# A change to a kernel

A Trainium2 kernel in raw Bass. Each change is traced through the code before it is run; then its result is given, and at the end why.

## The inputs

From the reference program:

~~~python
kernel_name = 'mk_conv_preact_d2_conv_nchw192_1a3352'
~~~

The reference program's inputs, by name, type and shape:

~~~text
x: float32 [32, 192, 56, 56]
L0_conv_W1: float32 [256, 192]
L0_conv_b1: float32 [256]
L0_conv_Wv: float32 [256, 192]
L0_conv_bv: float32 [256]
L0_conv_W2: float32 [192, 256]
L0_conv_b2: float32 [192]
L0_conv_alpha: float32 [1]
L0_conv_beta: float32 [1]
L1_conv_qkv_w: float32 [576, 192]
L1_conv_qkv_b: float32 [576]
L1_conv_proj_w: float32 [192, 192]
L1_conv_proj_b: float32 [192]
L1_conv_bias_table: float32 [49, 6]
~~~

## The kernel

This version passes the check below. Parts that the changes do not touch are left out, as marked.

~~~python
import concourse.bass as bass
from concourse import mybir
from contextlib import ExitStack
F32 = mybir.dt.float32
ALU = mybir.AluOpType
ACT = mybir.ActivationFunctionType
AX = mybir.AxisListType
B, C, H, W = 32, 192, 56, 56
HC = C // 2
NPIX = H * W
GROUPS = 32
GC = C // GROUPS
EPS = 1e-5
HEADS0, D0 = 8, 256
FOLD = 28
POOL = 14
TR = 4
TT = FOLD // TR
TOK = TR * FOLD
HM = HEADS0 * 4
HEADS1, DH, WIN = 6, 32, 7
PAD = WIN // 2
WP = W + 2 * PAD
QB = 8
KB = QB + 2 * PAD
NK = KB * KB
NBAND = H // QB
STRIPS = NBAND + 1
HP = STRIPS * QB
KA = QB * KB
KBB = NK - KA
# ... lines 32 to 49 stand in the diff
    slots = [[] for _ in range(SLOTS)]
# ... lines 51 to 65 stand in the diff
    slots[14].append((1, "norms"))
# ... lines 67 to 75 stand in the diff
    slots[END0 + 3].append((1, "gout"))
    for n in range(16):
        slots[OUT0 + n // 2].append((1, "out0", n))
    slots[STAT1 + 1].append((1, "mean", 1))
# ... lines 80 to 92 stand in the diff
    return by if isinstance(by, str) else by[job[3]]
ORDERED = [job for jobs in JOBS for job in jobs]
BANK = {job: n % 2 for n, job in enumerate(ORDERED)}
NTH = {job: 1 + sum(j[0] == job[0] for j in ORDERED[:n]) for n, job in enumerate(ORDERED)}
NTH_BY = {job: 1 + sum(j[0] == job[0] and emptier(j) == emptier(job) for j in ORDERED[:n])
          for n, job in enumerate(ORDERED)}
def before(job, turns):
    ran = [j for j in ORDERED if j[0] in turns]
# ... lines 101 to 107 stand in the diff
            return ctx.enter_context(nc.sbuf_tensor(name, shape, dt))
        class Signal:
            def __init__(self, name, per, once=0):
                self.sem, self.per, self.once = ctx.enter_context(nc.semaphore(name)), per, once
            def at(self, img, k):
# ... lines 113 to 123 stand in the diff
        probT = sb("probT", [KA, 2, 512])
        orec = sb("orec", [128, 2, NBAND])
# ... lines 126 to 137 stand in the diff
        ones = sb("ones", [128, 1])
        psums = sb("psums", [HC, 2, 16]); ssum = sb("ssum", [HC, 2]); nmean = sb("nmean", [HC, 2])
        ssq = sb("ssq", [HC, 2 * PIECES]); veps = sb("veps", [HC, 2, 2]); osum = sb("osum", [HC, 2, 8])
        rstd = sb("rstd", [HC + 1, 2, 2]); nmr = sb("nmr", [HC + 1, 2, 2]); r196 = sb("r196", [HC, 2])
        junk = sb("junk", [HC, PIECE], mybir.dt.bfloat16)
# ... lines 143 to 151 stand in the diff
        xT = sb("xT", [TOK, 4, C + 1])
        yacc = sb("yacc", [128, C + 2])
        rcnt = sb("rcnt", [128, 2]); ys = sb("ys", [128, C + 1]); ysT = sb("ysT", [HC + 1, 2, 128])
# ... lines 155 to 161 left out
        bank = [ctx.enter_context(nc.psum_tensor(f"bank{i}", [128, 512], F32)) for i in range(8)]
        psS, psT, psO, psX = bank[0:2], bank[2:4], bank[4:6], bank[6:8]
# ... lines 164 to 170 stand in the diff
                  (qk_s[:, :, :], qk), (pt_s[:, :, :], pt),
                  (cols[0:TOK, 16:17], everywhere(alpha)), (cols[0:TOK, 17:18], everywhere(beta)),
# ... lines 173 to 179 stand in the diff
        s_init = Signal("fills_done", 0)
        s_rows = Signal("bias_rows_filled", 0)
        s_fill = Signal("mask_filled", 0)
        s_scat = Signal("bias_scattered", 0)
        s_mask = Signal("mask_loaded", 0)
        s_sbias = Signal("query_bias_scaled", 0)
# ... lines 186 to 191 stand in the diff
        s_sq = Signal("square_sums_ready", 4 * PIECES)
        s_vred = Signal("variances_ready", 2)
        s_veps = Signal("variance_eps_ready", 2)
        s_rstd = Signal("rstd_ready", 2)
        s_nmr = Signal("shift_ready", 3)
# ... lines 197 to 204 left out
        s_nd = Signal("token_norms2_copied", TT)
        s_nrt = Signal("token_norms_ready", TT)
        s_rn = Signal("token_norm_steps", 2 * TT)
        s_z = Signal("cosines_ready", TT)
        s_e = Signal("sigmoid_exp_ready", TT)
        s_chain = Signal("argmax_steps", 7 * TT)
        s_won = Signal("similarities_masked", TT)
# ... lines 212 to 219 stand in the diff
        s_tr = Signal("probabilities_transposed", STEPS)
        s_trs = Signal("probabilities_transposed_copied", STEPS)
        s_av = Signal("attention_ready", NBAND * PAIRS)
# ... lines 223 to 225 left out
        s_job = [Signal(f"side_jobs{t}_filled", count(t)) for t in range(2)]
        s_emp = {(t, e): Signal(f"side_jobs{t}_emptied_by_{e}", count(t, e), once=1) for t in range(2) for e in ("act", "dve")}
# ... lines 228 to 231 left out
        def units(d):
            b, j = divmod(d, DUOS)
            return [(b, u % NBAND, ORDER[u // NBAND]) for u in range(2 * j, min(2 * j + 2, UNITS))]
# ... lines 235 to 242 stand in the diff
            turn(B - 2, 0, (0, 1))
            turn(B - 1, 1, (0,))
        block = ctx.enter_context(nc.Block())
        @block.sync
        def _(sp):
            def load(img, n):
# ... lines 249 to 326 stand in the diff
                        if slot == at:
                            pool.wait_ge(s_veps.sem, s_veps.at(nxt, g + 1))
                            nc.gpsimd.tensor_tensor(rstd[0:HC, g, :], veps[:, g, :], nhalf[0:HC, :], ALU.pow)\
                                .then_inc(s_rstd.sem, 1)
                    if slot == 15:
                        pool.wait_ge(s_cn2.sem, s_cn2.at(nxt, 1))
                        nc.gpsimd.tensor_tensor(cnrm[:, :], cn2[:, :], halfs[:, :], ALU.pow).then_inc(s_crt.sem, 1)
# ... lines 334 to 347 stand in the diff
                for e in range(2):
# ... lines 349 to 361 left out
            def empty(img, job):
                turn, kind, b = job[0:3]
                act.wait_ge(s_job[turn].sem, s_job[turn].at(img, NTH[job]))
                ps = psX[BANK[job]]
                if kind == "qk":
                    half, p = (0, 128) if job[3] == 0 else (1, 64)
                    for e in range(2):
                        dst = qbd[0:p, b % 3, half, :, 64 * e:64 * e + 64].rearrange("p n (r c) -> p n r c", c=QB)
                        last = nc.scalar.activation(dst, ps[0:p, 0:BAND].rearrange("p (r n c) -> p n r c", n=NBAND, c=QB),
                                                    ACT.Identity, bias=SBIAS[half][e][0:p], scale=SCALE[e][0:p])
                    if half:
                        dst = rows(kpad[0:64, 1, :], WP)[:, PAD + QB * b:PAD + QB * b + QB, PAD:PAD + W]
                        last = nc.scalar.activation(dst, rows(ps[64:128, 0:BAND]), ACT.Identity, bias=KBIAS(1)[64:128], scale=1.0)
                elif kind == "o":
                    c0, n4 = (0, 4) if job[3] == 0 else (4, 3)
                    for e in range(2):
                        src = ps[0:HC, 0:128 * n4].rearrange("p (n e r c) -> p e n r c", n=n4, e=2, c=QB)[:, e]
# ... lines 379 to 385 stand in the diff
                last.then_inc(s_emp[turn, "act"].sem, 1)
            def turn(img, n, turns):
                nxt = img + 1 if 0 in turns else img
                xn = xbuf[1 - n]
                for slot in range(SLOTS):
                    if 0 in turns and slot < STEPS:
                        act.wait_ge(s_max.sem, s_max.at(img, slot + 1))
                        if slot >= 3:
                            act.wait_ge(s_tr.sem, s_tr.at(img, slot - 2))
                        for j in range(len(units(slot))):
                            last = nc.scalar.activation(prob[:, slot % 3, j, 0:NK], msc[:, slot % 2, j, :], ACT.Exp,
                                                        bias=nmx[:, slot % 2, j:j + 1], scale=-1.0)
                        last.then_inc(s_exp.sem, 1)
                    d = slot - 2
                    if 0 in turns and 0 <= d < STEPS:
                        m = 256 * len(units(d))
                        act.wait_ge(s_tr.sem, s_tr.at(img, d + 1))
                        nc.scalar.activation(probT[:, d % 2, 0:m], psT[d % 2][0:KA, 0:m], ACT.Copy).then_inc(s_trs.sem, 1)
                    for job in JOBS[slot]:
                        if job[0] in turns and emptier(job) == "act":
                            empty(nxt if job[0] else img, job)
                    if 1 not in turns:
                        continue
                    for g, at in ((0, 8), (1, STAT1 + 2)):
                        for t in range(2):
                            if slot == at + t:
                                squares(nxt, xn, g, t)
                    if (c := chunk(slot, 6)) is not None:
                        act.wait_ge(s_z.sem, s_z.at(nxt, c + 1))
                        nc.scalar.activation(ee[:, :], zz[:, :], ACT.Exp, bias=NBETA, scale=NA).then_inc(s_e.sem, 1)
            images(act, turn)
# ... lines 417 to 426 stand in the diff
            nc.vector.tensor_scalar(cols[0:TOK, 0:2], cols[0:TOK, 16:18], -1.0, None, ALU.mult).then_inc(s_neg.sem, 1)
            dve.wait_ge(s_rows.sem, 5)
            def shift(nxt, g):
                dve.wait_ge(s_rstd.sem, s_rstd.at(nxt, g + 1))
# ... lines 431 to 440 stand in the diff
                if kind == "qk":
                    b = job[2]
# ... lines 443 to 452 stand in the diff
                    b, t = job[2:]
                    pix = xb[0:HC, t, b * BAND:(b + 1) * BAND]
# ... lines 455 to 459 left out
                elif kind == "var":
                    g = job[2]
                    nc.vector.tensor_reduce(veps[:, g, :], ps[0:HC, 0:2 * PIECES].rearrange("p (t k) -> p t k", t=2),
                                            AX.X, ALU.add).then_inc(s_vred.sem, 1)
                    dve.wait_ge(s_vred.sem, s_vred.at(img, g + 1))
                    nc.vector.tensor_scalar(veps[:, g, :], veps[:, g, :], EPS, None, ALU.add).then_inc(s_veps.sem, 1)
# ... lines 466 to 469 left out
                elif kind == "norms":
                    nc.vector.tensor_copy(cn2[:, :], ps[:, 0:32]).then_inc(s_cn2.sem, 1)
                    last = nc.vector.memset(rcnt[0:1, 1:2], 0.0)
# ... lines 473 to 482 stand in the diff
                        nc.vector.tensor_copy(yacc[:, :], ps[:, 0:C + 2])
# ... lines 484 to 502 left out
            def turn(img, n, turns):
                nxt = img + 1 if 0 in turns else img
                xb, xn = xbuf[n], xbuf[1 - n]
                for slot in range(SLOTS):
# ... lines 507 to 519 left out
                    for g in finished.get(slot - 4, []) if 0 in turns else ():
                        dve.wait_ge(s_av.sem, s_av.at(img, g + 1))
                        v = psO[g % 2][:, 0:NBAND * VW].rearrange("p (n w) -> p n w", w=VW)
                        nc.vector.reciprocal(orec[:, g % 2, :], v[:, :, DH]).then_inc(s_rec.sem, 1)
                        dve.wait_ge(s_rec.sem, s_rec.at(img, g + 1))
                        pair = ORDER[g % PAIRS]
                        for e in range(2):
                            q = slice(64 * e, 64 * e + 64)
                            last = nc.vector.tensor_tensor(
                                otok[q, :, DH * pair:DH * pair + DH], v[q, :, (DH + 1) * e:(DH + 1) * e + DH],
                                orec[q, g % 2, :, None].broadcast_to([64, NBAND, DH]), ALU.mult)
# ... lines 531 to 537 stand in the diff
                        if slot == 5 + t:
# ... lines 539 to 543 left out
                    if slot == 6:
                        dve.wait_ge(s_pool.sem, s_pool.at(nxt, 2))
                        nc.vector.tensor_reduce(ssum[:, :], psums[:, :, :], AX.X, ALU.add).then_inc(s_sum.sem, 1)
                    if slot == 12:
                        shift(nxt, 0)
                        nc.vector.tensor_scalar(r196[:, :], rstd[0:HC, 0, :], 1.0 / (POOL * POOL), None, ALU.mult)\
                            .then_inc(s_nmr.sem, 1)
# ... lines 551 to 574 left out
                    if (c := chunk(slot, 0)) is not None:
                        for t in range(2):
                            for fh in range(2):
                                src = rows(xn[:, t, :])[:, FOLD * fh + TR * c:FOLD * fh + TR * c + TR, :]
                                dst = xtok[:, c % 2, t, 2 * TOK * fh:2 * TOK * fh + 2 * TOK]
                                last = nc.vector.tensor_scalar(dst.rearrange("p (f r c) -> p f r c", f=2, r=TR),
                                                               src.rearrange("p r (f c) -> p f r c", f=2),
# ... lines 582 to 587 stand in the diff
                        dve.wait_ge(s_rn.sem, s_rn.at(nxt, 2 * c + 1))
                        nc.vector.reciprocal(mx[:, :], rm[:, :]).then_inc(s_rn.sem, 1)
                        dve.wait_ge(s_rn.sem, s_rn.at(nxt, 2 * c + 2))
                        nc.vector.tensor_tensor(by4(zz), nd[:, 32:160].rearrange("p (n m) -> p n m", m=4),
                                                mx[:, :, None].broadcast_to([TOK, 32, 4]), ALU.mult).then_inc(s_z.sem, 1)
                    if (c := chunk(slot, 7)) is not None:
                        k = 7 * c
                        top = mx[:, :, None].broadcast_to([TOK, 32, 4])
                        dve.wait_ge(s_e.sem, s_e.at(nxt, c + 1))
                        nc.vector.tensor_scalar(key[:, :], ee[:, :], 1.0, None, ALU.add).then_inc(s_chain.sem, 1)
# ... lines 598 to 611 left out
                        nc.vector.tensor_tensor(won[:, :], sim[:, :], key[:, :], ALU.mult).then_inc(s_won.sem, 1)
                    if slot == END0:
                        dve.wait_ge(s_emp[1, "dve"].sem, s_emp[1, "dve"].at(nxt, NTH_BY[1, "sums", TT - 1]))
                        nc.vector.tensor_scalar(rcnt[:, 0:1], yacc[:, C + 1:C + 2], 1.0, None, ALU.add).then_inc(s_rc.sem, 1)
                        dve.wait_ge(s_rc.sem, s_rc.at(nxt, 1))
                        nc.vector.reciprocal(rcnt[:, 0:1], rcnt[:, 0:1]).then_inc(s_rc.sem, 1)
                        dve.wait_ge(s_rc.sem, s_rc.at(nxt, 2))
                        nc.vector.tensor_scalar(ys[:, :], yacc[:, 0:C + 1], rcnt[:, 0:1], None, ALU.mult).then_inc(s_ys.sem, 1)
                    if slot == STAT1:
                        dve.wait_ge(s_emp[1, "dve"].sem, s_emp[1, "dve"].at(nxt, NTH_BY[1, "out0", 15]))
                        nc.vector.tensor_reduce(ssum[:, :], osum[:, :, :], AX.X, ALU.add).then_inc(s_sum.sem, 1)
                    if slot == STAT1 + 6:
                        shift(nxt, 1)
# ... lines 625 to 636 stand in the diff
                pe.wait_ge(s.sem, s.at(nxt if job[0] else img, NTH_BY[job]))
            def fill(img, nxt, job, turns):
                turn, kind = job[0:2]
                own = nxt if turn else img
# ... lines 641 to 644 left out
                if kind == "qk":
# ... lines 646 to 659 stand in the diff
                    c0, n4 = (0, 4) if job[3] == 0 else (4, 3)
                    pe.wait_ge(s_on.sem, s_on.at(own, PAIRS * (b + 1)))
# ... lines 662 to 668 left out
                elif kind == "mean":
                    pe.wait_ge(s_sum.sem, s_sum.at(own, job[2] + 1))
                    last = mm(ps[0:HC, 0:2], g_s[:, :], ssum[:, :], start=True, stop=True)
                elif kind == "var":
                    pe.wait_ge(s_sq.sem, s_sq.at(own, 2 * PIECES * (job[2] + 1)))
                    last = mm(ps[0:HC, 0:2 * PIECES], g_s[:, :], ssq[:, :], start=True, stop=True)
                elif kind == "centres":
# ... lines 676 to 682 stand in the diff
                elif kind == "norms":
                    pe.wait_ge(s_csq.sem, s_csq.at(own, 1))
                    last = mm(ps[:, 0:32], hsum_s[:, :], csq[:, :], start=True, stop=True)
                elif kind == "pixels":
                    pe.wait_ge(s_cbd.sem, s_cbd.at(own, 1))
                    for t in range(2):
                        for m in range(2):
# ... lines 690 to 699 stand in the diff
                    for k in range(2):
# ... lines 701 to 717 stand in the diff
                    wait_emptied(img, nxt, (1, "tok", c, 1))
                    if c == 0:
                        wait_emptied(img, nxt, (1, "centres"))
# ... lines 721 to 749 left out
                last.then_inc(s_job[turn].sem, 1)
            def turn(img, n, turns):
                nxt = img + 1 if 0 in turns else img
                for slot in range(SLOTS):
                    todo = [job for job in JOBS[slot] if job[0] in turns]
                    if 0 in turns and slot < STEPS:
                        if slot == 0:
                            for e in ("act", "dve"):
                                pe.wait_ge(s_emp[0, e].sem, s_emp[0, e].at(img, 0))
                                pe.wait_ge(s_emp[1, e].sem, s_emp[1, e].at(img, count(1, e)))
                        elif slot % DUOS == 0:
                            b = slot // DUOS
# ... lines 762 to 769 stand in the diff
                            half, p0 = pair // 2, 64 * (pair % 2)
                            keys = rows(kpad[p0:p0 + 64, half, :], WP)[:, QB * b:QB * b + KB, QB * c:QB * c + KB]
# ... lines 772 to 786 left out
                    for job in todo[1:2]:
                        fill(img, nxt, job, turns)
# ... lines 789 to 794 stand in the diff
                                pe.wait_ge(s_on.sem, s_on.at(img, g - 1))
                            for k, p in enumerate((KA, KBB)):
# ... lines 797 to 799 left out
                            if c == NBAND - 1:
                                last.then_inc(s_av.sem, 1)
# ... lines 802 to 804 left out
def kernel(x, L0_conv_W1, L0_conv_b1, L0_conv_Wv, L0_conv_bv, L0_conv_W2, L0_conv_b2, L0_conv_alpha, L0_conv_beta,
# ... lines 806 to 814 left out
    W1, W2, Wv, qkv, proj = (np.asarray(a) for a in (L0_conv_W1, L0_conv_W2, L0_conv_Wv, L1_conv_qkv_w, L1_conv_proj_w))
# ... lines 816 to 818 left out
    f = np.float32
    p = np.arange(128)
# ... lines 821 to 827 stand in the diff
    R, Cc = rc // 4, rc % 4
    fold, cen = 2 * (R // 2) + Cc // 2, 2 * (R % 2) + Cc % 2
    fsel = ((fold[:, None] == (fhm // 32)[None, :]) & (cen[:, None] == (fhm % 4)[None, :])).astype(f)
    cmask = ((p[:, None] // 32) == (np.arange(16) // 4)[None, :]).astype(f)
    tie = np.broadcast_to(np.array([4, 3, 2, 1], f), (TOK, 4))
    qscale = np.stack([((p // 32) % 2 == e).astype(f) * f(DH ** -0.5) for e in range(2)], 1)
    arrays = {
# ... lines 835 to 838 left out
        "alpha": np.asarray(L0_conv_alpha).reshape(1, 1), "beta": np.asarray(L0_conv_beta).reshape(1, 1),
# ... lines 840 to 846 stand in the diff
    ins = {}
    arrays = {f"in_{k}": np.ascontiguousarray(v) for k, v in arrays.items()}
    for k, v in arrays.items():
# ... lines 850 to 855 stand in the diff
~~~

## The check

Each version is built for the chip and then run in the instruction-level simulator with its race detector on. The run must end, and the outputs must be finite and agree with the reference within bounds. A version can fail by a data race, a semaphore race, a deadlock, NaN or inf, wrong values, a read of memory that it has not written, or a refusal by the build. The simulator fills memory that was never written with NaN and refuses most reads of bytes that still belong to an earlier tile. The race detector takes semaphore waits and drains, with what follows from them, as order. Queue order serves between TensorE's matmuls and transposes, except in the row-tile case below; on another engine it does not order a compute instruction's write after an earlier compute instruction's read, whatever the distance. It also counts as data races, when nothing orders them, two engines on one PSUM bank and 32-partition quadrant, reads included; two matmuls from different row tiles of one tiling mode into one bank and quadrant; and two Pool instructions in which different Q7 cores both read or both write the same 16 partitions, the cores being counted from each operand's start partition. A wait on an engine's compute instruction covers its earlier compute instructions. Most reads of SBUF or PSUM bytes last written under another tensor's name are refused, padding included.

## Change 1, to the kernel above

~~~diff
--- before.py
+++ after.py
@@ -32,18 +32,20 @@
 PAIRS = HEADS1 // 2
 VW = 2 * DH + 1
 BAND = QB * W
+VSTORES = 2
+VLOADS = QB
 NEG = -1.0e30
 UNITS = NBAND * PAIRS
 ORDER = (0, 2, 1)
 DUOS = (UNITS + 1) // 2
 STEPS = NBAND * DUOS
-PERIOD = 6
-CHUNK0 = 15
+PERIOD = 5
+CHUNK0 = 17
 END0 = CHUNK0 + PERIOD * (TT - 1) + 9
 OUT0 = END0 + 4
 STAT1 = OUT0 + 8
-HEAD1 = STAT1 + 7
-SLOTS = HEAD1 + 8
+HEAD1 = 77
+SLOTS = 83
 PIECES = 4
 PIECE = NPIX // PIECES
 def schedule():
@@ -51,15 +53,14 @@
     for b in range(NBAND):
         s = DUOS * b
         if b + 2 < NBAND:
-            slots[s + 1] += [(0, "qk", b + 2, 0), (0, "qk", b + 2, 1)]
-            slots[s + 2] += [(0, "qk", b + 2, 2)]
-        if b + 2 < STRIPS:
-            for n, at in enumerate((4, 6, 7, 9)):
-                slots[s + at].append((0, "v", b + 2, n))
-        slots[s + 16].append((0, "o", b, 0))
-        slots[s + 17].append((0, "o", b, 1))
-        for half in range(2):
-            slots[s + 19].append((0, "proj", b, half))
+            slots[s + 1].append((0, "qk", b + 2, 0))
+            slots[s + 2].append((0, "qk", b + 2, 1))
+            slots[s + 3].append((0, "qk", b + 2, 2))
+            for n in range(2):
+                slots[s + 4 + n].append((0, "v", b + 2, n))
+        for n in range(2):
+            slots[s + 15 + (b < NBAND - 1) * n].append((0, "o", b, n))
+            slots[s + 16 + (b < NBAND - 1) * (1 + n)].append((0, "proj", b, n))
     slots[7].append((1, "mean", 0))
     slots[10].append((1, "var", 0))
     slots[13].append((1, "centres"))
@@ -67,9 +68,9 @@
     slots[17].append((1, "pixels"))
     for n in reversed(range(TT)):
         c = CHUNK0 + PERIOD * n
-        slots[c + 1] += [(1, "feat", n, 0), (1, "feat", n, 1)]
-        slots[c + 2] += [(1, "tok", n, 0), (1, "tok", n, 1)]
-        slots[c + 3].append((1, "dots", n))
+        for f in range(4):
+            slots[c + 1 + f // 2].append((1, "feat", n, f))
+        slots[c + 4] += [(1, "tok", n, 0), (1, "tok", n, 1)]
         slots[c + 8].insert(0, (1, "sums", n))
     slots[END0 + 1].append((1, "sumsT"))
     slots[END0 + 2].append((1, "agg"))
@@ -80,13 +81,13 @@
     slots[STAT1 + 4].append((1, "var", 1))
     for b in range(2):
         for k in range(3):
-            slots[HEAD1 + b].append((1, "qk", b, k))
-        for n in range(4):
-            slots[HEAD1 + 2 + 2 * b + n // 2].append((1, "v", b, n))
+            slots[HEAD1 + 2 * b].append((1, "qk", b, k))
+        for n in range(2):
+            slots[HEAD1 + 2 * b + 1].append((1, "v", b, n))
     return slots
 JOBS = schedule()
 BY = {"qk": ("act", "dve", "act"), "v": "dve", "o": "act", "proj": "dve", "mean": "dve", "var": "dve",
-      "centres": "dve", "norms": "dve", "pixels": "dve", "feat": "act", "tok": "act", "dots": "dve",
+      "centres": "dve", "norms": "dve", "pixels": "dve", "feat": "act", "tok": "act",
       "sums": "dve", "sumsT": "dve", "agg": "dve", "gout": "dve", "out0": "dve"}
 def emptier(job):
     by = BY[job[1]]
@@ -101,7 +102,7 @@
     had = [j for j in ran[:ran.index(job)] if BANK[j] == BANK[job]]
     return had[-1] if had else None
 def build(nc, x, w1t, w1n, wvt, w2t, b2, alpha, beta, qk, qb, kb, vt, pt, pb, table, ident, gmat, hsum,
-          hcol, hmask, fsel, cmask, tie, qscale, out, scratch):
+          hmask, fsel, cmask, tie, qscale, out, scratch, vmap):
     ctx = ExitStack()
     with ctx:
         def sb(name, shape, dt=F32):
@@ -113,11 +114,11 @@
                 return img * self.per + (self.once + k)
         KP = (HC + 1, HC)
         xbuf = [sb(f"xbuf{n}", [HC + 1, 2, NPIX]) for n in range(2)]
-        xband = sb("xband", [HC, 2, 2, BAND])
-        patch = sb("patch", [HC + 1, 2, 2, NBAND, KA])
+        xband = sb("xband", [HC + 1, 2, 2, BAND])
         kpad = sb("kpad", [128, 2, WP * WP])
         qbd = sb("qbd", [128, 3, 2, NBAND, 128])
         vring = sb("vring", [KA, 3, NBAND, PAIRS * VW])
+        vst = sb("vst", [TOK, 2, BAND // TOK, PAIRS * VW])
         msc = sb("msc", [128, 2, 2, NK])
         nmx = sb("nmx", [128, 2, 2])
         prob = sb("prob", [128, 3, 2, 2 * KA])
@@ -126,12 +127,12 @@
         otok = sb("otok", [128, NBAND, HC])
         ochan = sb("ochan", [HC, 2, BAND])
         bmask = sb("bmask", [128, PAIRS, NK])
-        w1t_s = sb("w1t_s", [HC + 1, 2, D0]); w1n_s = sb("w1n_s", [128, 2, C + 1])
+        wq = sb("wq", [HC + 1, 2, 4, D0 + HM]); w1n_s = sb("w1n_s", [128, 2, C + 1])
         wvt_s = sb("wvt_s", [HC + 1, 2, D0]); w2t_s = sb("w2t_s", [128, 2, C])
         qk_s = sb("qk_s", [HC, 2, 2 * C]); vt_s = sb("vt_s", [HC + 1, 2, C]); pt_s = sb("pt_s", [HC, 2, C])
         cols = sb("cols", [128, 24])
         id_s = sb("id_s", [128, 128]); g_s = sb("g_s", [HC, HC]); hsum_s = sb("hsum_s", [128, 128])
-        hcol_s = sb("hcol_s", [128, 2, HEADS0]); hmask_s = sb("hmask_s", [128, 2, 128])
+        hmask_s = sb("hmask_s", [128, 2, 128])
         fsel_s = sb("fsel_s", [16, 128]); cmask_s = sb("cmask_s", [128, 16]); tie_s = sb("tie_s", [TOK, 4])
         halfs = sb("halfs", [128, 32])
         nhalf = sb("nhalf", [128, 2])
@@ -143,9 +144,8 @@
         pooled = sb("pooled", [HC + 1, 2, 16]); pooledT = sb("pooledT", [16, C + 1])
         cent = sb("cent", [128, 32]); csq = sb("csq", [128, 32]); cn2 = sb("cn2", [128, 32])
         cnrm = sb("cnrm", [128, 32]); cn = sb("cn", [128, 2, 16]); cbd = sb("cbd", [128, 2, 64])
-        qsim = sb("qsim", [HC + 1, 2, 4, HM])
         xtok = sb("xtok", [HC + 1, 2, 2, BAND])
-        sq = sb("sq", [128, 2, BAND])
+        sq = sb("sq", [TOK, 4, D0])
         nd = sb("nd", [TOK, 32 + 128])
         rn = sb("rn", [TOK, 32]); rm = sb("rm", [TOK, 32]); zz = sb("zz", [TOK, 128]); ee = sb("ee", [TOK, 128])
         mx = sb("mx", [TOK, 32]); sim = sb("sim", [TOK, 128]); key = sb("key", [TOK, 128]); won = sb("won", [TOK, 128])
@@ -164,7 +164,8 @@
         def rows(a, w=W):
             return a.rearrange("p (r c) -> p r c", c=w)
         everywhere = lambda a: bass.AP(a.tensor, 0, [[0, TOK], [1, 1]])
-        consts = ((w1t_s[0:HC + 1, 0, :], w1t[0:HC + 1]), (w1t_s[0:HC, 1, :], w1t[HC + 1:C + 1]),
+        by_fold = lambda lo, hi: bass.AP(w1t.tensor, lo * D0, [[D0, hi - lo], [0, 4], [1, D0]])
+        consts = ((wq[0:HC + 1, 0, :, 0:D0], by_fold(0, HC + 1)), (wq[0:HC, 1, :, 0:D0], by_fold(HC + 1, C + 1)),
                   (w1n_s[:, :, :], w1n), (w2t_s[:, :, :], w2t),
                   (wvt_s[0:HC + 1, 0, :], wvt[0:HC + 1]), (wvt_s[0:HC, 1, :], wvt[HC + 1:C + 1]),
                   (vt_s[0:HC + 1, 0, :], vt[0:HC + 1]), (vt_s[0:HC, 1, :], vt[HC + 1:C + 1]),
@@ -173,7 +174,7 @@
                   (cols[0:HC, 2:4], b2), (cols[0:HC, 4:6], pb), (cols[:, 6:7], qb[0:128]),
                   (cols[0:64, 7:8], qb[128:C]), (cols[:, 8:9], kb[0:128]), (cols[64:128, 9:10], kb[128:C]),
                   (cols[:, 10:12], qscale), (id_s[:, :], ident), (g_s[:, :], gmat), (hsum_s[:, :], hsum),
-                  (hcol_s[:, :, :], hcol), (hmask_s[:, :, :], hmask), (fsel_s[:, :], fsel), (cmask_s[:, :], cmask),
+                  (hmask_s[:, :, :], hmask), (fsel_s[:, :], fsel), (cmask_s[:, :], cmask),
                   (tie_s[:, :], tie))
         CONSTS = 16 * len(consts)
         s_const = Signal("consts_loaded", 0)
@@ -186,6 +187,10 @@
         s_neg = Signal("alpha_beta_negated", 0)
         s_x = [Signal(f"image_loaded_in_{n}", 16, once=32 - 16 * n) for n in range(2)]
         s_st = Signal("bands_stored", 16 * NBAND)
+        s_ones = Signal("value_tile_filled", 0)
+        s_frame = Signal("value_frame_stored", 0)
+        s_vst = Signal("values_stored", 16 * VSTORES * NBAND)
+        s_vload = Signal("value_strips_loaded", 16 * VLOADS * STRIPS)
         s_pool = Signal("pool_sums_ready", 2)
         s_sum = Signal("channel_sums_ready", 2)
         s_nmean = Signal("minus_means_ready", 2)
@@ -212,8 +217,7 @@
         s_rc = Signal("count_steps", 2)
         s_ys = Signal("cluster_sums_scaled", 1)
         s_xband = Signal("band_normalised", NBAND)
-        s_patch = Signal("key_patches_ready", STRIPS)
-        s_begun = {e: Signal(f"step_begun_by_{e}", 0) for e in ("dve", "pool")}
+        s_begun = {e: Signal(f"step_begun_by_{e}", 0) for e in ("dve",)}
         s_scores = Signal("scores_ready", STEPS)
         s_max = Signal("maxima_ready", STEPS)
         s_exp = Signal("probabilities_ready", STEPS)
@@ -235,8 +239,9 @@
         def chunk(slot, phase):
             n, r = divmod(slot - CHUNK0 - phase, PERIOD)
             return n if r == 0 and 0 <= n < TT else None
-        def images(engine, turn):
+        def images(engine, turn, then=lambda: None):
             turn(0, 1, (1,))
+            then()
             with engine.Fori(0, B // 2 - 1) as two:
                 turn(two * 2, 0, (0, 1))
                 turn(two * 2 + 1, 1, (0, 1))
@@ -249,78 +254,89 @@
                 for t in range(2):
                     sp.dma_start(xbuf[n][0:HC, t, :], x[bass.ds(img, 1), t * HC:(t + 1) * HC, :].rearrange("o p n -> (o p) n"))\
                         .then_inc(s_x[n].sem, 16)
+            load(0, 0)
             for dst, src in consts:
                 sp.dma_start(dst, src).then_inc(s_const.sem, 16)
-            load(0, 0)
+            sp.wait_ge(s_ones.sem, 2)
+            vrow = WP * PAIRS * VW
+            for r in range(0, HP, 8):
+                dst = bass.AP(vmap.tensor, r * vrow, [[PAIRS * VW, WP], [vrow, 8], [1, PAIRS * VW]])
+                sp.dma_start(dst, vst[0:WP, :, :, :].rearrange("p a n v -> p (a n) v")).then_inc(s_frame.sem, 16)
             load(1, 1)
-            def store(img, n):
-                for b in range(NBAND):
-                    sp.wait_ge(s_emp[0, "dve"].sem, s_emp[0, "dve"].at(img, NTH_BY[0, "proj", b, 1]))
-                    sp.dma_start(out[bass.ds(img, 1), :, b * BAND:(b + 1) * BAND].rearrange("o (t p) n -> (o p) t n", p=HC),
-                                 xbuf[n][0:HC, :, b * BAND:(b + 1) * BAND]).then_inc(s_st.sem, 16)
-            with sp.Fori(0, B // 2 - 1) as two:
-                for n in range(2):
-                    store(two * 2 + n, n)
-                    sp.wait_ge(s_st.sem, s_st.at(two * 2 + n, 16 * NBAND))
-                    load(two * 2 + (n + 2), n)
-            store(B - 2, 0)
-            store(B - 1, 1)
-            sp.wait_ge(s_st.sem, 16 * NBAND * B)
-        @block.gpsimd
-        def _(pool):
-            nc.gpsimd.memset(kpad[:, :, :], 0.0).then_inc(s_init.sem, 1)
-            nc.gpsimd.memset(patch[:, :, :, :, :], 0.0).then_inc(s_init.sem, 1)
-            nc.gpsimd.memset(prob[:, :, :, :], 0.0).then_inc(s_init.sem, 1)
-            nc.gpsimd.memset(vring[:, :, :, :], 1.0).then_inc(s_init.sem, 1)
-            nc.gpsimd.memset(halfs[:, :], 0.5).then_inc(s_init.sem, 1)
-            nc.gpsimd.memset(nhalf[:, :], -0.5).then_inc(s_init.sem, 1)
-            nc.gpsimd.memset(ones[:, :], 1.0).then_inc(s_init.sem, 1)
-            nc.gpsimd.memset(bmask[:, :, :], NEG).then_inc(s_fill.sem, 1)
-            pool.wait_ge(s_fill.sem, 1)
+            sp.wait_ge(s_fill.sem, 1)
             row = PAIRS * NK
-            pool.dma_start(scratch.rearrange("(p n) -> p n", n=row), bmask[:, :, :].rearrange("p a n -> p (a n)"))\
+            sp.dma_start(scratch.rearrange("(p n) -> p n", n=row), bmask[:, :, :].rearrange("p a n -> p (a n)"))\
                 .then_inc(s_scat.sem, 16)
-            pool.wait_ge(s_scat.sem, 16)
+            sp.wait_ge(s_scat.sem, 16)
             for par in range(2):
                 for pair in range(PAIRS):
                     for r in range(QB):
                         first = (par * 64 + r * QB) * row + pair * NK + r * KB
                         dst = bass.AP(scratch.tensor, first, [[row + 1, QB], [KB, WIN], [1, WIN]])
                         src = bass.AP(table.tensor, (2 * pair + par) * WIN * WIN, [[0, QB], [WIN, WIN], [1, WIN]])
-                        pool.dma_start(dst, src).then_inc(s_scat.sem, 16)
-            pool.wait_ge(s_scat.sem, 16 * (1 + 2 * PAIRS * QB))
-            pool.dma_start(bmask[:, :, :].rearrange("p a n -> p (a n)"), scratch.rearrange("(p n) -> p n", n=row))\
+                        sp.dma_start(dst, src).then_inc(s_scat.sem, 16)
+            sp.wait_ge(s_scat.sem, 16 * (1 + 2 * PAIRS * QB))
+            sp.dma_start(bmask[:, :, :].rearrange("p a n -> p (a n)"), scratch.rearrange("(p n) -> p n", n=row))\
                 .then_inc(s_mask.sem, 16)
-            pool.wait_ge(s_rows.sem, 5)
-            def fill(img, xb, turn, s):
-                if s >= 2:
-                    old = NTH[(0 if s - 2 >= 2 else 1), "v", s - 2, 3]
-                    old_turn = 0 if s - 2 >= 2 else 1
-                    pool.wait_ge(s_job[old_turn].sem, s_job[old_turn].at(img, old))
-                else:
-                    pool.wait_ge(s_nmr.sem, s_nmr.at(img, 3))
-                pool.sem_inc(s_begun["pool"].sem, 1)
-                top, bottom = max(0, PAD - QB * s), min(QB, H + PAD - QB * s)
-                v = patch[:, s % 2, :, :, :].rearrange("p t n (r c) -> p t n r c", c=KB)
-                for r0, r1 in ((0, top), (bottom, QB)):
-                    for t in range(2):
-                        if r0 < r1:
-                            nc.gpsimd.memset(v[:, t, :, r0:r1, :].rearrange("p n r c -> p n (r c)"), 0.0)
-                for t in range(2):
-                    for n0, n1, c0, c1 in ((0, 1, PAD, KB), (1, NBAND - 1, 0, KB), (NBAND - 1, NBAND, 0, KB - PAD)):
-                        src = bass.AP(xb, t * NPIX + (QB * s - PAD + top) * W + QB * n0 - PAD + c0,
-                                      [[2 * NPIX, HC + 1], [QB, n1 - n0], [W, bottom - top], [1, c1 - c0]])
-                        last = nc.gpsimd.tensor_scalar(v[:, t, n0:n1, top:bottom, c0:c1], src,
-                                                       rstd[:, 1, t:t + 1], nmr[:, 1, t:t + 1], ALU.mult, ALU.add)
-                last.then_inc(s_patch.sem, 1)
+            sp.wait_ge(s_frame.sem, 16 * HP // 8)
+            def store_values(img, turn, b):
+                sp.wait_ge(s_emp[turn, "dve"].sem, s_emp[turn, "dve"].at(img, NTH_BY[turn, "v", b, 1]))
+                if b or not (isinstance(img, int) and img == 0):
+                    sp.wait_ge(s_vload.sem, s_vload.at(img, 16 * VLOADS * (b if b < NBAND else STRIPS)))
+                for r in range(VSTORES):
+                    dst = bass.AP(vmap.tensor, (PAD + QB * b + r) * vrow + PAD * PAIRS * VW,
+                                  [[PAIRS * VW, W], [VSTORES * vrow, BAND // TOK], [1, PAIRS * VW]])
+                    sp.dma_start(dst, vst[W * r:W * r + W, b % 2, :, :]).then_inc(s_vst.sem, 16)
+            def load_strip(img, s, turns):
+                sp.wait_ge(s_vst.sem, s_vst.at(img, 16 * VSTORES * min(s + 1, NBAND)))
+                if s >= 3:
+                    sp.wait_ge(s_av.sem, s_av.at(img, PAIRS * (s - 2)))
+                elif 0 in turns and s < 2:
+                    sp.wait_ge(s_av.sem, s_av.at(img, 0))
+                for r in range(VLOADS):
+                    n = KA // VLOADS
+                    src = bass.AP(vmap.tensor, (QB * s + r) * vrow, [[PAIRS * VW, n], [QB * PAIRS * VW, NBAND], [1, PAIRS * VW]])
+                    sp.dma_start(vring[n * r:n * r + n, s % 3, :, :], src).then_inc(s_vload.sem, 16)
             def turn(img, n, turns):
                 nxt = img + 1 if 0 in turns else img
-                xb = xbuf[n] if 0 in turns else None
-                xn = xbuf[1 - n]
                 for slot in range(SLOTS):
                     b, j = divmod(slot, DUOS)
-                    if 0 in turns and j == 1 and b + 2 < STRIPS:
-                        fill(img, xb, 0, b + 2)
+                    if 0 in turns and j == 6 and b + 2 < STRIPS:
+                        if b + 2 < NBAND:
+                            store_values(img, 0, b + 2)
+                        load_strip(img, b + 2, turns)
+                    if 0 in turns and j == 8 and b >= 1:
+                        store(img, n, b - 1)
+                    for b in range(2):
+                        if 1 in turns and slot == HEAD1 + 2 * b + 2:
+                            store_values(nxt, 1, b)
+                            load_strip(nxt, b, turns)
+                if 0 in turns:
+                    store(img, n, NBAND - 1)
+            def store(img, n, b):
+                sp.wait_ge(s_emp[0, "dve"].sem, s_emp[0, "dve"].at(img, NTH_BY[0, "proj", b, 1]))
+                sp.dma_start(out[bass.ds(img, 1), :, b * BAND:(b + 1) * BAND].rearrange("o (t p) n -> p (o t) n", p=HC),
+                             xbuf[n][0:HC, :, b * BAND:(b + 1) * BAND]).then_inc(s_st.sem, 16)
+            turn(0, 1, (1,))
+            with sp.Fori(0, B // 2 - 1) as two:
+                for n in range(2):
+                    turn(two * 2 + n, n, (0, 1))
+                    sp.wait_ge(s_st.sem, s_st.at(two * 2 + n, 16 * NBAND))
+                    load(two * 2 + (n + 2), n)
+            turn(B - 2, 0, (0, 1))
+            turn(B - 1, 1, (0,))
+            sp.wait_ge(s_st.sem, 16 * NBAND * B)
+        @block.gpsimd
+        def _(pool):
+            nc.gpsimd.memset(kpad[:, :, :], 0.0).then_inc(s_init.sem, 1)
+            nc.gpsimd.memset(prob[:, :, :, :], 0.0).then_inc(s_init.sem, 1)
+            nc.gpsimd.memset(halfs[:, :], 0.5).then_inc(s_init.sem, 1)
+            nc.gpsimd.memset(nhalf[:, :], -0.5).then_inc(s_init.sem, 1)
+            nc.gpsimd.memset(ones[:, :], 1.0).then_inc(s_init.sem, 1)
+            nc.gpsimd.memset(bmask[:, :, :], NEG).then_inc(s_fill.sem, 1)
+            def turn(img, n, turns):
+                nxt = img + 1 if 0 in turns else img
+                for slot in range(SLOTS):
                     if 1 not in turns:
                         continue
                     for g, at in ((0, 11), (1, STAT1 + 5)):
@@ -334,14 +350,11 @@
                     if (c := chunk(slot, 4)) is not None:
                         pool.wait_ge(s_nd.sem, s_nd.at(nxt, c + 1))
                         nc.gpsimd.tensor_tensor(rn[:, :], nd[:, 0:32], halfs[0:TOK, :], ALU.pow).then_inc(s_nrt.sem, 1)
-                    if slot == HEAD1:
-                        fill(nxt, xn, 1, 0)
-                        fill(nxt, xn, 1, 1)
             images(pool, turn)
         @block.scalar
         def _(act):
             act.wait_ge(s_const.sem, CONSTS)
-            act.wait_ge(s_init.sem, 7)
+            act.wait_ge(s_init.sem, 5)
             for t in range(2):
                 act.sem_inc(s_emp[t, "act"].sem, 1)
             for t, p in ((0, 128), (1, 64)):
@@ -379,7 +392,11 @@
                         dst = ochan[:, e, :].rearrange("p (r n c) -> p n r c", n=NBAND, c=QB)[:, c0:c0 + n4]
                         last = nc.scalar.activation(dst, src, ACT.Copy)
                 elif kind == "feat":
-                    last = nc.scalar.activation(sq[:, job[3], :], ps[:, 0:BAND], ACT.Square)
+                    f = job[3]
+                    if f == 0 and b > 0:
+                        act.wait_ge(s_z.sem, s_z.at(img, b))
+                    nc.scalar.activation(sq[:, f, :], ps[0:TOK, 0:D0], ACT.Square)
+                    last = nc.scalar.activation(nd[:, 32 + HM * f:32 + HM * f + HM], ps[0:TOK, D0:D0 + HM], ACT.Copy)
                 elif kind == "tok":
                     last = nc.scalar.activation(xT[:, 2 * job[3]:2 * job[3] + 2, :].rearrange("p a n -> p (a n)"),
                                                 ps[0:TOK, 0:2 * (C + 1)], ACT.Copy)
@@ -417,10 +434,12 @@
         @block.vector
         def _(dve):
             dve.wait_ge(s_const.sem, CONSTS)
-            dve.wait_ge(s_init.sem, 7)
-            dve.wait_ge(s_mask.sem, 16)
+            dve.wait_ge(s_init.sem, 5)
             for t in range(2):
                 dve.sem_inc(s_emp[t, "dve"].sem, 1)
+            nc.vector.memset(vst[:, :, :, :], 0.0).then_inc(s_ones.sem, 1)
+            dve.wait_ge(s_ones.sem, 1)
+            nc.vector.memset(vst[:, :, :, :].rearrange("p a n (g w) -> p (a n g) w", w=VW)[:, :, DH:DH + 1], 1.0).then_inc(s_ones.sem, 1)
             for a, v in ((xbuf[0][HC:HC + 1, :, :], 1.0), (xbuf[1][HC:HC + 1, :, :], 1.0), (pooled[HC:HC + 1, 0, :], 1.0),
                          (rstd[HC:HC + 1, :, :], 1.0), (nmr[HC:HC + 1, :, :], 0.0)):
                 nc.vector.memset(a, v).then_inc(s_rows.sem, 1)
@@ -431,10 +450,10 @@
                 nc.vector.tensor_tensor(nmr[0:HC, g, :], nmean[:, :], rstd[0:HC, g, :], ALU.mult).then_inc(s_nmr.sem, 1)
             def normal_band(img, xb, b):
                 for t in range(2):
-                    last = nc.vector.tensor_scalar(xband[:, b % 2, t, :], xb[0:HC, t, BAND * b:BAND * b + BAND],
-                                                   rstd[0:HC, 1, t:t + 1], nmr[0:HC, 1, t:t + 1], ALU.mult, ALU.add)
+                    last = nc.vector.tensor_scalar(xband[:, b % 2, t, :], xb[:, t, BAND * b:BAND * b + BAND],
+                                                   rstd[:, 1, t:t + 1], nmr[:, 1, t:t + 1], ALU.mult, ALU.add)
                 last.then_inc(s_xband.sem, 1)
-            def empty(img, xb, xn, job):
+            def empty(img, xb, xn, job, turns):
                 turn, kind = job[0:2]
                 dve.wait_ge(s_job[turn].sem, s_job[turn].at(img, NTH[job]))
                 ps = psX[BANK[job]]
@@ -443,10 +462,11 @@
                     dst = rows(kpad[:, 0, :], WP)[:, PAD + QB * b:PAD + QB * b + QB, PAD:PAD + W]
                     last = nc.vector.tensor_scalar(dst, rows(ps[:, 0:BAND]), KBIAS(0), None, ALU.add)
                 elif kind == "v":
-                    b, c0 = job[2], 2 * job[3]
-                    m = min(2, NBAND - c0)
-                    dst = vring[:, b % 3, c0:c0 + m, :].rearrange("p n (a w) -> p (n a) w", w=VW)
-                    src = ps[0:KA, 0:m * C].rearrange("p (a e c) -> p a e c", e=2, c=DH)
+                    b, k0 = job[2], 2 * job[3]
+                    if turns == (1,) and b == 0 and k0 == 0:
+                        dve.wait_ge(s_frame.sem, 16 * HP // 8)
+                    dst = vst[:, b % 2, k0:k0 + 2, :].rearrange("p n (a w) -> p (n a) w", w=VW)
+                    src = ps[0:TOK, 0:2 * C].rearrange("p (a e c) -> p a e c", e=2, c=DH)
                     for e in range(2):
                         last = nc.vector.tensor_copy(dst[:, :, (DH + 1) * e:(DH + 1) * e + DH], src[:, :, e, :])
                 elif kind == "proj":
@@ -473,10 +493,7 @@
                 elif kind == "pixels":
                     for t in range(2):
                         src = ps[0:KP[t], 128 * t:128 * t + 128].rearrange("p (m f n) -> p m f n", m=2, f=4)
-                        last = nc.vector.tensor_copy(qsim[0:KP[t], t, :, :].rearrange("p f (m n) -> p m f n", m=2), src)
-                elif kind == "dots":
-                    nc.vector.tensor_copy(nd[:, :], ps[0:TOK, 0:160]).then_inc(s_nd.sem, 1)
-                    last = nc.vector.memset(rcnt[0:1, 1:2], 0.0)
+                        last = nc.vector.tensor_copy(wq[0:KP[t], t, :, D0:D0 + HM].rearrange("p f (m n) -> p m f n", m=2), src)
                 elif kind == "sums":
                     c = job[2]
                     if c == 0:
@@ -531,7 +548,7 @@
                         last.then_inc(s_on.sem, 1)
                     for job in JOBS[slot]:
                         if job[0] in turns and emptier(job) == "dve":
-                            empty(nxt if job[0] else img, xb, xn, job)
+                            empty(nxt if job[0] else img, xb, xn, job, turns)
                     if 1 not in turns:
                         continue
                     for t in range(2):
@@ -582,6 +599,10 @@
                                                                rstd[:, 0, t:t + 1], nmr[:, 0, t:t + 1], ALU.mult, ALU.add)
                         last.then_inc(s_xtok.sem, 1)
                     by4 = lambda a: a[:, :].rearrange("p (n m) -> p n m", m=4)
+                    if (c := chunk(slot, 3)) is not None:
+                        dve.wait_ge(s_emp[1, "act"].sem, s_emp[1, "act"].at(nxt, NTH_BY[1, "feat", c, 3]))
+                        nc.vector.tensor_reduce(nd[:, 0:32], sq[:, :, :].rearrange("p f (h c) -> p (f h) c", c=D0 // HEADS0),
+                                                AX.X, ALU.add).then_inc(s_nd.sem, 1)
                     if (c := chunk(slot, 5)) is not None:
                         dve.wait_ge(s_nrt.sem, s_nrt.at(nxt, c + 1))
                         nc.vector.tensor_scalar(rm[:, :], rn[:, :], 1e-12, None, ALU.max).then_inc(s_rn.sem, 1)
@@ -625,12 +646,12 @@
                         dve.wait_ge(s_nmr.sem, s_nmr.at(nxt, 3))
                         for b in range(2):
                             normal_band(nxt, xn, b)
-            images(dve, turn)
+            images(dve, turn, lambda: dve.wait_ge(s_mask.sem, 16))
         @block.tensor
         def _(pe):
             mm, mm_t = nc.tensor.matmul, nc.tensor.transpose
             pe.wait_ge(s_const.sem, CONSTS)
-            pe.wait_ge(s_init.sem, 7)
+            pe.wait_ge(s_init.sem, 5)
             pe.wait_ge(s_rows.sem, 5)
             def wait_emptied(img, nxt, job):
                 s = s_emp[job[0], emptier(job)]
@@ -646,14 +667,14 @@
                     b, k = job[2:]
                     pe.wait_ge(s_xband.sem, s_xband.at(own, b + 1))
                     for t in range(2):
-                        last = mm(ps[:, 0:BAND], qk_s[:, t, 128 * k:128 * k + 128], xband[:, b % 2, t, :], start=(t == 0), stop=(t == 1))
+                        last = mm(ps[:, 0:BAND], qk_s[:, t, 128 * k:128 * k + 128], xband[0:HC, b % 2, t, :], start=(t == 0), stop=(t == 1))
                 elif kind == "v":
                     b = job[2]
-                    pe.wait_ge(s_patch.sem, s_patch.at(own, b + 1))
-                    for c in range(2 * job[3], min(2 * job[3] + 2, NBAND)):
-                        o = C * (c % 2)
+                    pe.wait_ge(s_xband.sem, s_xband.at(own, b + 1))
+                    for k in range(2):
+                        o, q = C * k, TOK * (2 * job[3] + k)
                         for t in range(2):
-                            last = mm(ps[0:KA, o:o + C], patch[0:KP[t], b % 2, t, c, :], vt_s[0:KP[t], t, :],
+                            last = mm(ps[0:TOK, o:o + C], xband[0:KP[t], b % 2, t, q:q + TOK], vt_s[0:KP[t], t, :],
                                       start=(t == 0), stop=(t == 1))
                 elif kind == "o":
                     b = job[2]
@@ -676,7 +697,7 @@
                     pe.wait_ge(s_pooled.sem, s_pooled.at(own, 1))
                     for m in range(2):
                         for t in range(2):
-                            mm(ps[:, 16 * m:16 * m + 16], w1t_s[0:KP[t], t, 128 * m:128 * m + 128],
+                            mm(ps[:, 16 * m:16 * m + 16], wq[0:KP[t], t, 0, 128 * m:128 * m + 128],
                                pooled[0:KP[t], t, :], start=(t == 0), stop=(t == 1))
                     mm_t(ps[0:16, 64:64 + HC + 1], pooled[0:HC + 1, 0, :], id_s[0:HC + 1, 0:HC + 1])
                     last = mm_t(ps[0:16, 64 + HC + 1:64 + C + 1], pooled[0:HC, 1, :], id_s[0:HC, 0:HC])
@@ -690,10 +711,12 @@
                             last = mm(ps[0:KP[t], 128 * t + 64 * m:128 * t + 64 * m + 64],
                                       w1n_s[:, m, (HC + 1) * t:(HC + 1) * t + KP[t]], cbd[:, m, :], start=True, stop=True)
                 elif kind == "feat":
-                    c, m = job[2:]
+                    c, f = job[2:]
                     pe.wait_ge(s_xtok.sem, s_xtok.at(own, c + 1))
+                    if c == 0 and f == 0:
+                        wait_emptied(img, nxt, (1, "pixels"))
                     for t in range(2):
-                        last = mm(ps[:, 0:BAND], w1t_s[0:KP[t], t, 128 * m:128 * m + 128], xtok[0:KP[t], c % 2, t, :],
+                        last = mm(ps[0:TOK, 0:D0 + HM], xtok[0:KP[t], c % 2, t, TOK * f:TOK * f + TOK], wq[0:KP[t], t, f, :],
                                   start=(t == 0), stop=(t == 1))
                 elif kind == "tok":
                     c, h = job[2:]
@@ -701,17 +724,6 @@
                         o, q = (C + 1) * k, TOK * (2 * h + k)
                         mm_t(ps[0:TOK, o:o + HC + 1], xtok[0:HC + 1, c % 2, 0, q:q + TOK], id_s[0:HC + 1, 0:HC + 1])
                         last = mm_t(ps[0:TOK, o + HC + 1:o + C + 1], xtok[0:HC, c % 2, 1, q:q + TOK], id_s[0:HC, 0:HC])
-                elif kind == "dots":
-                    c = job[2]
-                    wait_emptied(img, nxt, (1, "feat", c, 1))
-                    wait_emptied(img, nxt, (1, "pixels"))
-                    for f in range(4):
-                        q = slice(TOK * f, TOK * f + TOK)
-                        for m in range(2):
-                            mm(ps[0:TOK, HEADS0 * f:HEADS0 * f + HEADS0], sq[:, m, q], hcol_s[:, m, :], start=(m == 0), stop=(m == 1))
-                        for t in range(2):
-                            last = mm(ps[0:TOK, 32 + HM * f:32 + HM * f + HM], xtok[0:KP[t], c % 2, t, q], qsim[0:KP[t], t, f, :],
-                                      start=(t == 0), stop=(t == 1))
                 elif kind == "sums":
                     c = job[2]
                     pe.wait_ge(s_won.sem, s_won.at(own, c + 1))
@@ -762,8 +774,6 @@
                             if 2 <= b + 1 < NBAND:
                                 for k in (1, 2):
                                     wait_emptied(img, nxt, (0, "qk", b + 1, k))
-                            if 2 <= b + 1:
-                                wait_emptied(img, nxt, (0, "v", b + 1, 3))
                         if slot >= 2:
                             pe.wait_ge(s_max.sem, s_max.at(img, slot - 1))
                         for j, (b, c, pair) in enumerate(units(slot)):
@@ -789,6 +799,8 @@
                     d = slot - 3
                     if 0 in turns and 0 <= d < STEPS:
                         pe.wait_ge(s_trs.sem, s_trs.at(img, d + 1))
+                        if d % DUOS == 0:
+                            pe.wait_ge(s_vload.sem, s_vload.at(img, 16 * VLOADS * (d // DUOS + 2)))
                         for j, (b, c, pair) in enumerate(units(d)):
                             g = PAIRS * b + ORDER.index(pair)
                             if c == 0 and g >= 2:
@@ -821,7 +833,6 @@
     chan = np.arange(HC)
     gmat = ((chan[:, None] // GC) == (chan[None, :] // GC)).astype(f) / f(GC * NPIX)
     hsum = ((p[:, None] // 32) == (p[None, :] // 32)).astype(f)
-    hcol = np.stack([((4 * m + p[:, None] // 32) == np.arange(HEADS0)[None, :]).astype(f) for m in range(2)], 1)
     fhm = np.arange(128)
     hmask = np.stack([((4 * m + p[:, None] // 32) == ((fhm % 32) // 4)[None, :]).astype(f) for m in range(2)], 1)
     rc = np.arange(16)
@@ -840,7 +851,7 @@
         "qk": halves(np.concatenate([qkv[:128], qkv[C:C + 128], qkv[128:C], qkv[C + 128:2 * C]], 0).T), "qb": qkv_b[:C, None], "kb": qkv_b[C:2 * C, None],
         "vt": with_bias(qkv[2 * C:].T, qkv_b[2 * C:]), "pt": projT,
         "pb": np.asarray(L1_conv_proj_b).reshape(2, HC).T, "table": np.asarray(L1_conv_bias_table).T,
-        "ident": np.eye(128, dtype=f), "gmat": gmat, "hsum": hsum, "hcol": hcol, "hmask": hmask, "fsel": fsel,
+        "ident": np.eye(128, dtype=f), "gmat": gmat, "hsum": hsum, "hmask": hmask, "fsel": fsel,
         "cmask": cmask, "tie": tie, "qscale": qscale,
     }
     nc = bacc.Bacc("TRN2", target_bir_lowering=False, num_devices=1)
@@ -850,6 +861,7 @@
         ins[k[3:]] = nc.dram_tensor(k, v.shape, mybir.dt.from_np(v.dtype), kind="ExternalInput").ap()
     out = nc.dram_tensor("out_0", (B, C, NPIX), F32, kind="ExternalOutput").ap()
     scratch = nc.dram_tensor("mask_scratch", (128 * PAIRS * NK,), F32, kind="Internal").ap()
-    build(nc, out=out, scratch=scratch, **ins)
+    vmap = nc.dram_tensor("value_map", (HP * WP * PAIRS * VW,), F32, kind="Internal").ap()
+    build(nc, out=out, scratch=scratch, vmap=vmap, **ins)
     r = run_bass_kernel_spmd(nc, [arrays], core_ids=[0])
     return r.results[0]["out_0"].reshape(B, C, H, W)
~~~

### Trace

1. The hunks, in order.
 - Constants: `VSTORES`, `VLOADS`, `PERIOD = 5`, `CHUNK0 = 17`, `HEAD1 = 77`, `SLOTS = 83`.
 - Schedule: two `v` jobs per band instead of four per strip; new `o`/`proj` slots; four `feat` jobs; `dots` gone.
 - Buffers: `patch`, `qsim`, `hcol_s`, `w1t_s` go; `vst` and `wq` come; `xband` gains a row; `sq` becomes token-major; DRAM `vmap` is new.
 - Semaphores: `s_ones`, `s_frame`, `s_vst`, `s_vload` added; `s_patch` and the `"pool"` entry of `s_begun` removed.
 - SP: runs the mask set-up, frame stores, value stores, strip loads and output stores.
 - Pool: `fill` and three waits gone; `s_init` counts 5.
 - ACT `feat` writes `sq` and `nd`; DVE `v` writes `vst`; DVE reduces `sq`.
 - PE: `v` reads `xband`, `feat` reads `wq`, AV waits on `s_vload`.

2. Numbers. QB=8, BAND=448, TOK=112, UNITS=21, DUOS=11, STEPS=77, STRIPS=8, HP=64, WP=62, KA=112. END0=17+30+9=56, OUT0=60, STAT1=68. Last `o` jobs sit in slot 81 and last `proj` in 82, inside 83 slots. AV of band 6 ends at d=76, slot 79; `otok` follows in slot 80. The schedule fits.

3. Space. Per partition: `patch` −12544, `qsim` −1024, `hcol_s` −64, `w1t_s` to `wq` +7168, `sq` +512, `vst` +6240. Net is +288 bytes; the whole total cannot be formed because some allocations are left out.

4. Start-up. Do the counts agree? Pool increments `s_init` for kpad, prob, halfs, nhalf and ones: five, as awaited. DVE zeroes `vst`, waits `s_ones` 1, sets the ones columns; SP waits 2. Eight frame DMAs cover 64 rows, 128 increments, and `16 * HP // 8` is 128. The first `v` emptier waits `s_frame` 128 before overwriting `vst`. Pool lost its `s_rows` wait; does it still order its reads of `nhalf` after the memset? It waits `s_veps`, which comes from DVE after `dve.wait_ge(s_init.sem, 5)`. Closed.

5. `xband` row 96: DVE computes 1·1+0 from the rows filled under `s_rows`, so the `v` bias row is written. Reuse: band b+4 overwrites the slot of band b+2 in a later group of slots, after DVE has emptied `v` of b+2, which follows PE through `s_job`. Closed.

6. `wq`. Columns 0:256 come from the constant DMA, 256:288 from the `pixels` emptier for KP rows. PE waits `wait_emptied(img, nxt, (1, "pixels"))` before the first `feat`. Output `ps[0:TOK, 0:288]` is 1152 bytes, within one 2 KiB bank, as the Trainium skill's PSUM page requires. The next image's `pixels` is behind `s_job`, hence behind earlier `feat` reads. Closed.

7. `sq` and `nd`. Does ACT overwrite while DVE or Pool still reads? For c>0, ACT waits `s_z.at(img, b)`; `s_z` of chunk c−1 follows DVE's reduce and Pool's read of `nd` (through `s_nrt`). It is issued at phase 5 of c−1, slot 17+5c, one slot before `feat` c. For c=0 ACT already waited the last `s_z` before its exp. DVE's reduce waits `feat` 3 emptied. Pool waits `s_nd`. Closed.

8. PERIOD 5. `xtok[c % 2]` is rewritten at 17+5c; `tok` of c−2 ran at slot 17+5c−6, and DVE emptied `sums` of c−2 at 17+5c−2, later in the job order. `xT` is rewritten at phase 9, after `sums` at phase 8. Closed.

9. `vst` reuse. Band b' is written at slot 11(b'−2)+4. PE at slot 11(b'−3)+3 waited for strips 0..b'−2, and `load_strip(b'−2)` waited for stores of bands 0..b'−2. The DVE write follows PE's job. The data reuse closes provided each `s_vload` count means the strips it names.

10. `vmap` addresses. Token 112k+56r+c is row 2k+r; the store uses row PAD+8b+r with step two rows, four times. Strip s reads rows 8s..8s+7; `load_strip(s)` waits 32·min(s+1,7) on `s_vst`. Stores of a later image first wait the whole previous `s_vload` total. `vring` slot s%3 waits `s_av` 3(s−2), or the previous image's total. Closed.

11. Do `s_vload` counts name particular strips? Each strip is eight DMAs, 128 increments. PE waits `16 * VLOADS * (d // DUOS + 2)`: for band k, 128(k+2), meant as strips 0..k+1. The Trainium skill's DMA page says completion is not FIFO per issuing engine, and that DMAs in flight on one semaphore can fill each other's counts. So strip k+2 must not be issued until strips 0..k+1 have landed.
 First trip, k=0: PE waits 256. SP issues strip 2 after `store_values(img, 0, 2)`, which waits `s_vload` 256. Closed.
 Middle, k=3: strip 5 is issued after `store_values` of band 5, which waits 640; PE waits 640. Closed.
 k=4: strip 6 is issued after `store_values` of band 6 waits 768; PE waits 768. Closed.
 Last, k=5: PE at d=55, slot 58, waits 896, meaning strips 0..6. SP at slot 61 has b=5, b+2=7; `if b + 2 < NBAND` is false, so `store_values` and its `s_vload` wait are skipped. `load_strip(7)` waits only `s_vst` 224 and `s_av` 3·5=15.

12. Does `s_av` 15 imply strip 6 landed? Fifteen groups are bands 0..4; band 4 needed 768, strips 0..5. Its last product is at d=54, before PE's wait for 896. So no. `s_vst` 224 concerns stores. SP's wait between the two loads, `store(img, n, 3)` at slot 52, is on `proj` of band 3, which needs strips 0..4. None names strip 6.

13. Hence strips 6 and 7 may be in flight together on `s_vload`. With 768 counted, the wait for 896 can be met by any 128 of 256 increments, some from strip 7 while part of strip 6 is missing. Strip 6 was issued about eleven slots earlier, so in simulated time it very likely landed and the values would be right; the missing order remains. It recurs in every image.

14. k=6 waits 1024, the whole image, and the next image's loads come after `store_values` waits that total. `s_vst` is always awaited in full before the next store. `s_scat`, `s_frame` and `s_const` are awaited as totals or with everything earlier drained. Only the strip 7 load is exposed.

15. Deadlock. SP's strip 7 wait needs PE through d=54, which needs only strips up to 5. At slot 79 SP waits all AV of the image, which needs strip 7 already issued. Output stores wait `proj` at slot 11b+7 or earlier, taken at 11b+8. No cycle shows.

16. Weighing. Data order, operands and counts close elsewhere. The one fault is the wait for 896 on `s_vload`, which increments of strips 6 and 7 can both meet because strip 7 skips the wait that every other strip from 1 on has. The forecast is a semaphore race; the remaining chance is that the detector credits the actual arrival order on the single SP queue.

Verdict before the run: it fails with a semaphore race (chance of passing: 36 in 100).

### Result

The version failed with a semaphore race.

~~~text
SemaphoreRace: PE (I-11407) waits for semaphore $114 value_strips_loaded >= 896, which can be met by SP (I-308) (incremented it to 784), SP (I-309) (incremented it to 800), SP (I-310) (incremented it to 816), SP (I-311) (incremented it to 832), SP (I-312) (incremented it to 848), SP (I-313) (incremented it to 864), SP (I-314) (incremented it to 880), SP (I-315) (incremented it to 896) and also by SP (I-309) (incremented it to 800), SP (I-310) (incremented it to 816), SP (I-311) (incremented it to 832), SP (I-312) (incremented it to 848), SP (I-313) (incremented it to 864), SP (I-314) (incremented it to 880), SP (I-315) (incremented it to 896), SP (I-328) (incremented it to 912): on hardware the wait may pass after either.
~~~

## Trying a fix

Step 11 found this, with steps 12 and 13. I-11407 is PE's wait for 896; I-308 to I-315 raise 784 to 896, strip 6 alone, while I-328, reaching 912, is strip 7's first load. Strip 7 needs the missing `s_vload` wait for 896 before it is issued.

~~~diff
--- before.py
+++ after.py
@@ -289,4 +289,6 @@
                     sp.dma_start(dst, vst[W * r:W * r + W, b % 2, :, :]).then_inc(s_vst.sem, 16)
             def load_strip(img, s, turns):
+                if s == NBAND:
+                    sp.wait_ge(s_vload.sem, s_vload.at(img, 16 * VLOADS * NBAND))
                 sp.wait_ge(s_vst.sem, s_vst.at(img, 16 * VSTORES * min(s + 1, NBAND)))
                 if s >= 3:
~~~

SP now issues strip 7 only after all 896 increments of strips 0 to 6, so its own increments are ordered after those PE counts. Strips 1 to 6 and the next image's first load already have such waits in `store_values`. The new wait needs only loads issued earlier, so it adds no deadlock, and it takes no space. The remaining risk is a later fault that the stop at the first race hid, perhaps in left-out lines. Chance of passing: 85 in 100.

The patched version passed the check.

I-308 to I-315 raise the count from 768, not from 784, to 896. The passing run confirms the order of the `s_vload` counts and that the wait brings no deadlock; the patched version was not run on a chip. The patch cures the fault. It adds one wait in each image and gives up only the freedom to have strips 6 and 7 in flight together. Strips 0 to 6 keep their waits, and the printed lines show no other load to mend.

## Why change 1 failed

The deciding rule is the Trainium skill's DMA page: completion is not FIFO per issuing engine, and DMAs in flight on one semaphore can fill each other's count. Before the change no DMA wrote `vring`: DVE copied the values in, and PE's `wait_emptied(img, nxt, (0, "v", b + 1, 3))` counted one engine's instructions.

The page reports stale reads on trn2, so a chip can be harmed: PE could read unfinished rows of `vring`. This kernel on a chip: not run.

The trace in hindsight. Steps 11 to 13 decided it, and they hold. The passing run of the patched version, which adds only the wait that they found missing, bears them out.

Step 9 is false at its first band: "PE at slot 11(b'−3)+3" gives slot −8 for b'=2. There the wait of 256 at d=0, slot 3, precedes the write at slot 4, so the reuse still closes. Its slot formula also fails for bands 0 and 1 of the next image, which are written at slots 78 and 80; PE's wait for 1024 at slot 69 comes before both.

Step 10's "waits `s_av` 3(s−2), or the previous image's total" is false for s=2, which takes neither branch; SP's earlier wait for strip 0 covers it.

Step 1's "three waits gone" is a miscount: outside `fill` Pool loses four, on `s_fill`, twice on `s_scat`, and on `s_rows`; nothing later rests on the number.

Step 5's reuse rests partly on the left-out call of `normal_band`. The first result settles step 16's doubt whether the detector credits SP's arrival order: it does not.

To carry over. When DMA loads share one counting semaphore and a consumer waits for intermediate totals, check every load that an awaited total leaves out, the last ones especially: it must be ordered after the increments that make up that total, as by a wait in the issuer, or after the consumer's wait. Check too that no `if` skips the wait that gives this order.
